# A change to a kernel

A Trainium2 kernel in raw Bass. Each change is traced through the code before it is run; then its result is given, and at the end why.

## The inputs

From the reference program:

~~~python
kernel_name = 'mk_metaformer_d1_conv_nchw256_r4_01f3b1'
~~~

The reference program's inputs, by name, type and shape:

~~~text
x: float32 [8, 64, 32, 32]
L0_conv_Wqkv: float32 [192, 64]
L0_conv_bqkv: float32 [192]
L0_conv_Wout: float32 [64, 64]
L0_conv_bout: float32 [64]
L0_ffn_Wr: float32 [64, 8]
L0_ffn_br: float32 [8]
L0_ffn_W1: float32 [8, 64, 128]
L0_ffn_b1: float32 [8, 128]
L0_ffn_W2: float32 [8, 128, 64]
L0_ffn_b2: float32 [8, 64]
L0_ffn_gamma: float32 [64]
L0_ffn_beta: float32 [64]
~~~

## The kernel

This version passes the check below. Parts that the changes do not touch are left out, as marked.

~~~python
from contextlib import ExitStack
import concourse.bass as bass
from concourse import mybir
from concourse.alu_op_type import AluOpType as ALU
F32 = mybir.dt.float32
F16 = mybir.dt.float16
BF16 = mybir.dt.bfloat16
U32 = mybir.dt.uint32
ACT = mybir.ActivationFunctionType
AX_X = mybir.AxisListType.X
P = 128
B, C, N = 8, 64, 1024
NP = B // 2
CH = N // P
G2 = 2 * CH
HALF = N // 2
HEADS = 8
D = C // HEADS
E, F = 8, 128
TOP = 2
RSQRT = 13.314428630185905
RS_A0, RS_A1, RS_A2, RS_A3 = -3.0727744284785232, 1.6324990948619877, 2.8033168883754556, 4.4108093219280375
CAPACITY = float(-(-(B * N * 5 // 4) // E))
EPS_C, EPS_T = 1e-6, 1e-5
S_U, S_W = 16.0, 64.0
_COLS = [("wT", 3 * C + E), ("wvT", C), ("woT", C), ("bk", C), ("b2T", E), ("b1T", E), ("br", E),
         ("bq", 1), ("bv", 1), ("bout", 1), ("gamma", 1), ("beta", 1)]
_CONS = [("ident", P), ("cen2", P), ("cend", P), ("mean2", 32), ("mask", C)]
_CONB = [("sel", CH * P), ("identb", P), ("cenr", C)]
def offsets(cols):
    at, out = 0, {}
    for name, n in cols:
        out[name] = (at, at + n)
        at += n
    return out, at
OFF_W, W_COLS = offsets(_COLS)
OFF_C, C_COLS = offsets(_CONS)
OFF_B, B_COLS = offsets(_CONB)
def build_program(nc, x_tok, x_cha, small, w12, consts, constb, out):
    with ExitStack() as ctx:
        def sb(name, shape, dt=F32):
            return ctx.enter_context(nc.sbuf_tensor(name, shape, dt))
        def sem(name):
            return ctx.enter_context(nc.semaphore(name))
        wsm = sb("wsm", [P, W_COLS])
        cst = sb("cst", [P, C_COLS])
        cstb = sb("cstb", [P, B_COLS], BF16)
        w12_sb = sb("w12_sb", [P, E * F])
        XT = sb("XT", [P, NP, N])
        X = sb("X", [P, NP, N])
        T = sb("T", [P, NP, N])
        UT = sb("UT", [P, NP, CH, P + 2])
        U = sb("U", [P, NP, N])
        SQ = sb("SQ", [P, 2, N])
        UF = sb("UF", [P, NP, N])
        HI = sb("HI", [P, NP, N], F16)
        LO = sb("LO", [P, NP, N], F16)
        ST = sb("ST", [P, B, N], F16)
        H = sb("H", [P, 2, 2, N])
        ZS, V, OUT = U, XT, XT
# ... lines 61 to 77 left out
        A = sb("A", [P, 2, 2, C])
# ... lines 79 to 82 left out
        RW = sb("RW", [P, 2, HALF])
# ... lines 84 to 91 left out
        RR = sb("RR", [3 * G2, 2, P], BF16)
# ... lines 93 to 96 left out
        SR = sb("SR", [P, 2, 2 * P])
# ... lines 98 to 115 left out
        def w(name, p0=0, p1=P):
            a, b = OFF_W[name]
            return wsm[p0:p1, a:b]
        def cf(name, p0=0, p1=P):
            a, b = OFF_C[name]
            return cst[p0:p1, a:b]
        def cb(name, p0=0, p1=P):
            a, b = OFF_B[name]
            return cstb[p0:p1, a:b]
        def moments(i):
            src = small_bank[0][:, 0:HALF].rearrange("p (g r) -> p g r", r=32)
            return src[:, :, 2 * E + 2 * i:2 * E + 2 * i + 2]
        def moments_of(bank):
            return bank.rearrange("p (s h q r) -> p s h q r", s=2, h=2, r=32)[:, :, :, :, 0:2]
        def by_half(ap):
            return ap.rearrange("p (q h b) -> p h q b", h=2, b=2)
        WQ, WK = slice(0, C), slice(C, 2 * C)
        pA = ctx.enter_context(nc.psum_tensor("pA", [P, N], F32))
        pB = ctx.enter_context(nc.psum_tensor("pB", [P, N], F32))
        pC = ctx.enter_context(nc.psum_tensor("pC", [P, N], F32))
        pS = ctx.enter_context(nc.psum_tensor("pS", [P, HALF], F32))
        pM = ctx.enter_context(nc.psum_tensor("pM", [P, HALF], F32))
        ut, tt = pA, pA
        cv = [[pC[:, 0:HALF], pC[:, HALF:N]], [pS[:, :], pB[:, HALF:N]]] * 2
        rb = [[pB[:, HALF:N], pA[:, HALF:N]], [pS[:, :], pM[:, :]], [pC[:, 0:HALF], pC[:, HALF:N]], [pS[:, :], pM[:, :]]]
        h_ps, y_ps = [pA, pB], pC
        G1 = P + 2
        small_bank = [pS, pB]
        def pair_view(ap):
            return ap.rearrange("p (l c) -> p l c", l=2)
        ps_g = [q[:, 0:2 * G1] for q in small_bank]
        ps_p1 = [pair_view(q[:, 260:388]) for q in small_bank]
        ps_vb = [pair_view(q[:, 0:128]) for q in small_bank]
        ps_s = [pair_view(q[:, 128:256]) for q in small_bank]
        ps_aw = pB[:, 0:HALF]
        ps_b1, ps_mt, ps_cb = ps_p1, ps_vb, [q[:, 388:392] for q in small_bank]
        ps_w1 = [pM[:, :], pB[:, HALF:N]]
        ps_w2 = [pC[:, 0:HALF // 2], pC[:, HALF:HALF + HALF // 2]]
        ps_st, ps_sc = pM, [pS, pB]
        ps_rt3 = [q[0:3 * G2, 0:P // 2].bitcast(BF16) for q in (pS, pS, pS, pB)]
        rb3 = [[pS[:, :], pS[:, :]]] * (NP - 1) + [[pB[:, HALF:N], pA[:, HALF:N]]]
        ps_lg = [pM, pA[:, 0:HALF]]
        s_cst, s_cstb, s_wsm, s_w1, s_w2 = sem("s_cst"), sem("s_cstb"), sem("s_wsm"), sem("s_w1"), sem("s_w2")
        s_uf = [sem(f"s_uf{i}") for i in range(B)]
        s_xt = [sem(f"s_xt{p}") for p in range(NP)]
        s_xh = [[sem(f"s_xh{p}{h}") for h in range(2)] for p in range(2)]
        s_x = [sem(f"s_x{p}") for p in range(NP)]
        s_ut = [sem(f"s_ut{p}") for p in range(NP)]
        s_fin = [sem(f"s_fin{i}") for i in range(2 * NP)]
        s_st = [sem(f"s_st{p}") for p in range(NP + 1)]
        s_out = [sem(f"s_out{p}") for p in range(NP)]
        names = ("ones wz iota onesm brzz brz wrz wrd w1f wcp wcv bvz bvd gram gs tb u p1 p1s s_ps sms exs a_sb b1 b1s mt mts "
                 "cbs conv t sq2 sqz msq st sr w1p w1h w1l w2p w2v pow1 tt bt sc red2 pow2 rb hi lo lgm lg lr rexp1 rexp2 "
                 "half_tanh rx1 rx2 rx3 wkd top w1g "
                 "g2 b1d c2d mm1 gelu mm2 zs sq3 row3 rw3 mom3 red3 pow3 s3 rt3 rr3 rb3 vv tbeta dve pool").split()
        s = {n: sem("s_" + n) for n in names}
        block = ctx.enter_context(nc.Block())
        def split3(engine, link, b, n, src, done):
            to = slice(b, b + n)
            link(engine.tensor_copy(R3[:, to, 0, :], src))
            engine.tensor_tensor(rd[:, to, :], src, R3[:, to, 0, :], ALU.subtract)
            link(engine.tensor_tensor(R3[:, to, 1, :], src, R3[:, to, 0, :], ALU.subtract))
            engine.tensor_tensor(R3[:, to, 2, :], rd[:, to, :], R3[:, to, 1, :], ALU.subtract).then_inc(done, 1)
        def add_residual(engine, queue, p, h):
            queue.wait_ge(s["vv"], 2 * p + h + 1)
            queue.wait_ge(s["tbeta"], p + 1)
            cols = slice(h * HALF, (h + 1) * HALF)
            engine.tensor_tensor(OUT[:, p, cols], V[:, p, cols], T[:, p, cols], ALU.add).then_inc(s_fin[2 * p + h], 1)
        @block.sync
        def _(sp):
            for p in range(2):
                sp.dma_start(XT[:, p, 0:HALF], x_tok[:, p, 0:HALF]).then_inc(s_xh[p][0], 16)
            sp.dma_start(wsm[:, :], small).then_inc(s_wsm, 16)
            for p in range(2, NP):
                sp.dma_start(XT[:, p, :], x_tok[:, p, :]).then_inc(s_xt[p], 16)
            for p in range(NP):
                for b in range(2):
                    sp.dma_start(X[0:C, p, b * HALF:(b + 1) * HALF],
                                 x_cha[b * C:(b + 1) * C, p, 0:HALF]).then_inc(s_x[p], 16)
            for b in range(2):
                cols = slice(b * HALF, (b + 1) * HALF)
                for half, src, done in ((0, HI, s["hi"]), (1, LO, s["lo"])):
                    sp.wait_ge(done, b + 1)
                    for h in range(2):
                        sp.dma_start(ST[half * C:(half + 1) * C, b, h * HALF:(h + 1) * HALF],
                                     src[h * C:(h + 1) * C, 0, cols]).then_inc(s_st[b], 16)
            for p in range(1, NP):
                for half, src, done in ((0, HI, s["hi"]), (1, LO, s["lo"])):
                    sp.wait_ge(done, 2 * p + 2)
                    for h in range(2):
                        sp.dma_start(ST[half * C:(half + 1) * C, 2 * p:2 * p + 2, h * HALF:(h + 1) * HALF],
                                     src[h * C:(h + 1) * C, p, :].rearrange("c (b n) -> c b n", b=2)
                                     ).then_inc(s_st[p + 1], 16)
            for p in range(NP):
                for b in range(2):
                    sp.wait_ge(s_fin[2 * p + b], 1)
                    for h in range(2 if p < NP - 1 else 1):
                        sp.dma_start(out[b * C:(b + 1) * C, p, h * HALF:(h + 1) * HALF],
                                     OUT[h * C:(h + 1) * C, p, b * HALF:(b + 1) * HALF]).then_inc(s_out[p], 16)
            for p in range(NP):
                sp.wait_ge(s_out[p], 64)
        @block.scalar
        def _(act):
            for p in range(2):
                act.dma_start(XT[:, p, HALF:N], x_tok[:, p, HALF:N]).then_inc(s_xh[p][1], 16)
            act.dma_start(cst[:, :], consts).then_inc(s_cst, 16)
            for part, done in ((0, s_w1), (1, s_w2)):
                for h in range(2):
                    act.dma_start(w12_sb[h * C:(h + 1) * C, part * HALF:(part + 1) * HALF],
                                  w12[part * C:(part + 1) * C, h * HALF:(h + 1) * HALF]).then_inc(done, 16)
            act.dma_start(cstb[:, :], constb).then_inc(s_cstb, 16)
            for p in range(NP):
                for b in range(2):
                    act.dma_start(X[C:P, p, b * HALF:(b + 1) * HALF],
                                  x_cha[b * C:(b + 1) * C, p, HALF:N]).then_inc(s_x[p], 16)
            def evac_gram(g):
                act.wait_ge(s["gram"], g + 1)
                nc.scalar.copy(Gs[:, g, :], ps_g[g]).then_inc(s["gs"], 1)
            def evac_u(p):
                act.wait_ge(s["tb"], p + 1)
                nc.scalar.copy(U[:, p, :], ut[:, :]).then_inc(s["u"], 1)
            def softmax_exp(g):
                act.wait_ge(s["sms"], g + 1)
                for l in range(2):
                    last = nc.scalar.activation(Ex[:, g, l, :], sm[:, g, l, :], ACT.Exp, bias=nmx[:, g, l:l + 1],
                                                accum_out=ssum[:, g, 0, l:l + 1])
                last.then_inc(s["exs"], 1)
            def evac_b1(g):
                act.wait_ge(s["b1"], g + 1)
                nc.scalar.copy(B1s[:, g, :, :], ps_b1[g]).then_inc(s["b1s"], 1)
            def evac_mt(g):
                act.wait_ge(s["mt"], g + 1)
                nc.scalar.copy(MTs[:, 2 * g:2 * g + 2, :], ps_mt[g]).then_inc(s["mts"], 1)
            def split_w1(h):
                act.wait_ge(s["w1p"], h + 1)
                src = ps_w1[h].rearrange("p (e f) -> p e f", f=F)
                e = slice(h * E // 2, (h + 1) * E // 2)
                nc.scalar.mul(w1hl[:, e, 0, :], src, S_W).then_inc(s["w1h"], 1)
                nc.scalar.mul(w1f[:, h * HALF:(h + 1) * HALF], ps_w1[h], S_W).then_inc(s["w1f"], 1)
            def evac_scores(p):
                act.wait_ge(s["st"], p + 1)
                if p >= 2:
                    act.wait_ge(s["sc"], p - 1)
                nc.scalar.copy(SR[:, p % 2, :], ps_st[:, 0:2 * P]).then_inc(s["sr"], 1)
            def square_means():
                act.wait_ge(s["sc"], 2)
                nc.scalar.activation(msq[:, :].rearrange("p (g h) -> p g h", h=2), moments(0),
                                     ACT.Square).then_inc(s["msq"], 1)
            def square_t(p, b):
                act.wait_ge(s["t"], 2 * p + b + 1)
                cols = slice(b * HALF, (b + 1) * HALF)
                nc.scalar.activation(UF[:, p, cols], T[:, p, cols], ACT.Square).then_inc(s["sq2"], 1)
            def round_hi(p, b):
                act.wait_ge(s_uf[2 * p + b], 1)
                cols = slice(b * HALF, (b + 1) * HALF)
                nc.scalar.copy(HI[:, p, cols], UF[:, p, cols]).then_inc(s["hi"], 1)
            def add_beta(p):
                nc.scalar.activation(T[:, p, :], T[:, p, :], ACT.Identity, bias=w("beta")).then_inc(s["tbeta"], 1)
            act.wait_ge(s["wcp"], 1)
            nc.scalar.mul(wTc[:, WQ], ps_aw[:, 0:C], D ** -0.5)
            nc.scalar.copy(wTc[:, C:3 * C], ps_aw[:, C:3 * C])
            nc.scalar.mul(bqs[:, :], w("bq"), D ** -0.5)
            nc.scalar.copy(b2c[:, :], ps_aw[:, 260:260 + E])
            act.wait_ge(s["sqz"], 1)
            for h in range(2):
                nc.scalar.copy(wrbd[h * C:(h + 1) * C, h * E:(h + 1) * E],
                               ps_aw[h * C:(h + 1) * C, 3 * C:3 * C + E]).then_inc(s["wrd"], 1)
            nc.scalar.copy(wvc[:, :], ps_aw[:, 300:300 + C]).then_inc(s["wcv"], 1)
            act.wait_ge(s["bvz"], 1)
            act.wait_ge(s_wsm, 16)
            for b in range(2):
                nc.scalar.copy(bvbd[b * C:(b + 1) * C, b:b + 1], w("bv", b * C, (b + 1) * C)).then_inc(s["bvd"], 1)
            evac_u(0)
            evac_gram(0)
            split_w1(0)
# ... lines 291 to 315 left out
            for h in range(2):
                nc.scalar.copy(w2c[:, h * HALF // 2:(h + 1) * HALF // 2], ps_w2[h]).then_inc(s["w2v"], 1)
            nc.scalar.activation(gtab[:, :], w("bout"), ACT.Gelu)
            act.wait_ge(s["rx2"], 1)
            nc.scalar.activation(rx[:, 1, :], rx[:, 0, :], ACT.Tanh, scale=0.5).then_inc(s["rexp2"], 1)
            round_hi(1, 0)
            def half_tanh():
                act.wait_ge(s["rx3"], 1)
                nc.scalar.activation(rsm[:, 7, :], rsm[:, 6, :], ACT.Tanh, scale=0.5).then_inc(s["half_tanh"], 1)
            def first_expert(k, b):
                act.wait_ge(s["top"], 1)
                return nc.scalar.value_load(i8[0:1, b, k:k + 1], min_val=0, max_val=E - 1)
            def gelu_bias(p, k, b):
                if p == 0:
                    return w("b1T")[:, bass.ds(first_expert(k, b), 1)]
                act.wait_ge(s["b1d"], k + 1)
                return b1s[:, k, 2 * p + b:2 * p + b + 1]
            def gelu(p, k, b):
                step = TOP * p + k
                bias = gelu_bias(p, k, b)
                act.wait_ge(s["mm1"], 2 * step + b + 1)
                if step >= 2:
                    act.wait_ge(s["mm2"], step - 1)
                nc.scalar.activation(H[:, step % 2, b, :], h_ps[b][:, :], ACT.Gelu, bias=bias,
                                     scale=1.0 / (S_U * S_W)).then_inc(s["gelu"], 1)
            def square_z(p):
                act.wait_ge(s["mm2"], TOP * (p + 1))
                act.wait_ge(s["c2d"], 1)
                if p >= 2:
                    act.wait_ge(s["row3"], p - 1)
                for n, b in enumerate((1, 0)):
                    if n:
                        act.wait_ge(s["zs"], 2 * p + 1)
                    cols = slice(b * HALF, (b + 1) * HALF)
                    nc.scalar.activation(SQ[:, p % 2, cols], y_ps[:, cols], ACT.Square,
                                         bias=c2[:, 2 * p + b:2 * p + b + 1]).then_inc(s["sq3"], 1)
            def evac_rows3(p):
                act.wait_ge(s["row3"], p + 1)
                if p >= 2:
                    act.wait_ge(s["mom3"], p - 1)
                nc.scalar.copy(RW[:, p % 2, 0:HALF // 2], pM[:, 0:HALF // 2]).then_inc(s["rw3"], 1)
            for step in range(TOP * NP):
                p, k = step // TOP, step % TOP
                if k == 1 and p >= 1:
                    square_z(p - 1)
                gelu(p, k, 0)
                if k == 1 and p >= 1:
                    evac_rows3(p - 1)
                if step == 0:
                    half_tanh()
                gelu(p, k, 1)
                if step == 0:
                    round_hi(1, 1)
                elif step + 1 < NP:
                    for b in range(2):
                        round_hi(step + 1, b)
                if k == 1:
                    add_beta(p)
            square_z(NP - 1)
            evac_rows3(NP - 1)
            for b in range(2):
                act.wait_ge(s_fin[2 * NP - 2 + b], 1)
                act.dma_start(out[b * C:(b + 1) * C, NP - 1, HALF:N],
                              OUT[C:P, NP - 1, b * HALF:(b + 1) * HALF]).then_inc(s_out[NP - 1], 16)
        @block.gpsimd
        def _(pool):
            count = [0]
            def link(ins):
                count[0] += 1
                ins.then_inc(s["pool"], 1)
                pool.wait_ge(s["pool"], count[0])
            nc.gpsimd.memset(wz[:, :], 1.0).then_inc(s["wz"], 1)
            nc.gpsimd.memset(UT[:, :, :, 0:P + 2:P + 1], 1.0).then_inc(s["ones"], 1)
            nc.gpsimd.memset(bvbd[:, :], 0.0).then_inc(s["bvz"], 1)
            def low(p, b):
                pool.wait_ge(s["hi"], 2 * p + b + 1)
                cols = slice(b * HALF, (b + 1) * HALF)
                nc.gpsimd.tensor_tensor(LO[:, p, cols], UF[:, p, cols], HI[:, p, cols],
                                        ALU.subtract).then_inc(s["lo"], 1)
            def low_w1(h):
                pool.wait_ge(s["w1f"], h + 1)
                e = slice(h * E // 2, (h + 1) * E // 2)
                nc.gpsimd.tensor_tensor(w1hl[:, e, 1, :],
                                        w1f[:, h * HALF:(h + 1) * HALF].rearrange("p (e f) -> p e f", f=F),
                                        w1hl[:, e, 0, :], ALU.subtract).then_inc(s["w1l"], 1)
            def load_expert(p, k, b):
                return nc.gpsimd.value_load(i8[0:1, 2 * p + b, k:k + 1], min_val=0, max_val=E - 1)
            def gather_w1(p, k, b, expert):
                if p >= 2:
                    pool.wait_ge(s["mm1"], 2 * TOP * (p - 1))
                nc.gpsimd.tensor_copy(w1g[:, p % 2, k, b, :, :], w1hl[:, bass.ds(expert, 1), :, :]).then_inc(s["w1g"], 1)
            def load_experts(p):
                pool.wait_ge(s["top"], min(p + 1, 3))
                experts = [[load_expert(p, k, b) for b in range(2)] for k in range(TOP)]
                for k in range(TOP):
                    for b in range(2):
                        gather_w1(p, k, b, experts[k][b])
                return experts
            def gather_w2(p, experts):
                if p >= 2:
                    pool.wait_ge(s["mm2"], TOP * (p - 1))
                for k in range(TOP):
                    for b in range(2):
                        nc.gpsimd.tensor_tensor(w2g[:, p % 2, b, k, :], w2c[:, bass.ds(experts[k][b] * C, C)],
                                                wk[:, 2 * p + b, k:k + 1].broadcast_to([P, C]),
                                                ALU.mult).then_inc(s["g2"], 1)
            nc.gpsimd.memset(wrbd[:, :], 0.0).then_inc(s["sqz"], 1)
            nc.gpsimd.memset(sqbd[:, :], 0.0).then_inc(s["sqz"], 1)
            nc.gpsimd.memset(brz[:, :], 0.0).then_inc(s["brzz"], 1)
            nc.gpsimd.memset(ones_m[:, :], 1.0 / (S_U * N)).then_inc(s["onesm"], 1)
            for e in range(E):
                nc.gpsimd.memset(iota[:, e:e + 1], float(e)).then_inc(s["iota"], 1)
            pool.wait_ge(s["sqz"], 2)
            pool.wait_ge(s["iota"], E)
            for h in range(2):
                nc.gpsimd.memset(wrbd[h * C:(h + 1) * C, 2 * E + h:2 * E + h + 1], C ** -0.5).then_inc(s["wrz"], 1)
                nc.gpsimd.memset(sqbd[h * C:(h + 1) * C, 2 * E + 2 + h:2 * E + 3 + h], 1.0).then_inc(s["wrz"], 1)
                pool.wait_ge(s["wrz"], 2 * h + 2)
            pool.wait_ge(s_wsm, 16)
            pool.wait_ge(s["brzz"], 1)
            nc.gpsimd.tensor_copy(brz[:, :].rearrange("p (b k e) -> p b k e", b=4, e=E)[:, :, 0, :],
                                  w("br").unsqueeze(1).broadcast_to([P, 4, E])).then_inc(s["brz"], 1)
            pool.wait_ge(s["a_sb"], 1)
            low_w1(0)
# ... lines 440 to 476 left out
        def _(dve):
            count = [0]
            def link(ins, between=None):
                count[0] += 1
                ins.then_inc(s["dve"], 1)
                if between:
                    between()
                dve.wait_ge(s["dve"], count[0])
# ... lines 485 to 490 left out
                link(nc.vector.scalar_tensor_tensor(out=q, in0=t, scalar=RS_A0, in1=t, op0=ALU.add,
                                                    op1=ALU.mult), between)
                link(nc.vector.scalar_tensor_tensor(out=t, in0=q, scalar=RS_A2, in1=t, op0=ALU.add,
                                                    op1=ALU.add), between)
                link(nc.vector.scalar_tensor_tensor(out=t, in0=q, scalar=RS_A1, in1=t, op0=ALU.add,
                                                    op1=ALU.mult), between)
                nc.vector.scalar_tensor_tensor(out=out, in0=t, scalar=RS_A3, in1=y, op0=ALU.add,
                                               op1=ALU.mult).then_inc(done, 1)
            def token_stats(p, j):
                if p < 2 and j % (CH // 2) == 0:
                    dve.wait_ge(s_xh[p][j // (CH // 2)], 16)
                if p >= 2 and j == 0:
                    dve.wait_ge(s_xt[p], 16)
                return nc.vector.bn_stats(bst[:, p, j, :], XT[:, p, j * P:(j + 1) * P].rearrange("p (b c) -> p c b", b=2))
            def square_sums(st, p, n):
                return st[:, p:p + n, :, :].rearrange("p n j (h s) -> p (n j) h s", s=3)[:, :, :, 2]
            def rstd1(p, n, between=None):
                cols = slice(p * G2, (p + n) * G2)
                link(nc.vector.tensor_scalar(v1[:, cols].rearrange("p (k h) -> p k h", h=2), square_sums(bst, p, n),
                                             RSQRT / C, RSQRT * EPS_C, ALU.mult, ALU.add), between)
                rsqrt(v1[:, cols], n * G2, rt1[:, p:p + n, :].rearrange("p n k -> p (n k)"), s["pow1"], between, p * G2)
            def scale1(p):
                dve.wait_ge(s["pow1"], p // 2 + 1)
                for j0 in (0, CH // 2):
                    j1 = j0 + CH // 2
                    nc.vector.tensor_tensor(
                        UT[:, p, j0:j1, 1:P + 1].rearrange("p j (b c) -> p j b c", b=2),
                        XT[:, p, j0 * P:j1 * P].rearrange("p (j b c) -> p j b c", b=2, c=C),
                        rt1[:, p, 2 * j0:2 * j1].rearrange("p (j b) -> p j b", b=2).unsqueeze(3)
                        .broadcast_to([P, CH // 2, 2, C]), ALU.mult).then_inc(s_ut[p], 1)
            def att_p1(g):
                dve.wait_ge(s["p1"], g + 1)
                bk = w("bk").unsqueeze(1).broadcast_to([P, 2, C])
                link(nc.vector.scalar_tensor_tensor(out=vbs[:, g, 0, :, :], in0=bk, scalar=float(N), in1=ps_vb[g],
                                                    op0=ALU.mult, op1=ALU.add))
                for l in range(2):
                    last = nc.vector.scalar_tensor_tensor(
                        out=p1s[:, g, l, :], in0=w("bk"), scalar=Gs[:, g, l * G1:l * G1 + 1], in1=ps_p1[g][:, l, :],
                        op0=ALU.mult, op1=ALU.add)
                last.then_inc(s["p1s"], 1)
                link(nc.vector.scalar_tensor_tensor(out=vbs[:, g, 1, :, :], in0=vbs[:, g, 0, :, :],
                                                    scalar=bqs[:, 0:1],
                                                    in1=cf("mask").unsqueeze(1).broadcast_to([P, 2, C]),
                                                    op0=ALU.mult, op1=ALU.add))
            def att_scores(g):
                dve.wait_ge(s["s_ps"], g + 1)
                link(nc.vector.tensor_tensor(sm[:, g, :, :], vbs[:, g, 1, :, :], ps_s[g], ALU.add))
                nc.vector.tensor_reduce(nmx[:, g, :], sm[:, g, :, :], AX_X, ALU.max, negate=True).then_inc(s["sms"], 1)
            def att_probs(g):
                dve.wait_ge(s["exs"], g + 1)
                link(nc.vector.reciprocal(ssum[:, g, 1, :], ssum[:, g, 0, :]))
                nc.vector.tensor_tensor(A[:, g, :, :], Ex[:, g, :, :],
                                        ssum[:, g, 1, :].unsqueeze(2).broadcast_to([P, 2, C]),
                                        ALU.mult).then_inc(s["a_sb"], 1)
            def att_bias(g):
                dve.wait_ge(s["mts"], g + 1)
                nc.vector.tensor_tensor(cbs[:, 4 * g:4 * g + 4], w("bout").broadcast_to([P, 4]), ps_cb[g],
                                        ALU.add).then_inc(s["cbs"], 1)
            def residual1(p, batches=(0, 1)):
                dve.wait_ge(s["cbs"], p // 2 + 1)
                dve.wait_ge(s_x[p], 64)
                for b in batches:
                    cols, i = slice(b * HALF, (b + 1) * HALF), 2 * p + b
                    dve.wait_ge(s["conv"], i + 1)
                    nc.vector.scalar_tensor_tensor(out=T[:, p, cols], in0=cv[p][b], scalar=cbs[:, i:i + 1],
                                                   in1=X[:, p, cols], op0=ALU.add, op1=ALU.add).then_inc(s["t"], 1)
            def turned_stats(p, b):
                dve.wait_ge(s["tt"], 2 * (p - NP // 2) + b + 1)
                for j in range(b * CH // 2, (b + 1) * CH // 2):
                    last = nc.vector.bn_stats(bst2[:, p, j, :],
                                              tt[:, j * P:(j + 1) * P].rearrange("p (h c) -> p c h", h=2))
                last.then_inc(s["bt"], 1)
            def squared_stats():
                dve.wait_ge(s["sc"], 2)
                dve.wait_ge(s["msq"], 1)
                nc.vector.tensor_tensor(square_sums(bst2, 0, 2), moments(1), msq[:, :].rearrange("p (g h) -> p g h", h=2),
                                        ALU.subtract).then_inc(s["bt"], 1)
            def rstd2():
                dve.wait_ge(s["bt"], NP + 1)
                dve.wait_ge(s["pow1"], NP // 2)
                link(nc.vector.tensor_scalar(v2[:, :].rearrange("p (k h) -> p k h", h=2), square_sums(bst2, 0, NP),
                                             RSQRT / (C * S_U ** 2), RSQRT * EPS_T / S_U ** 2, ALU.mult, ALU.add))
                rsqrt(v2[:, :], NP * G2, r2[:, :, :].rearrange("p n k -> p (n k)"), s["pow2"])
            def weigh_scores(g):
                dve.wait_ge(s["sc"], 2 * g + 2)
                dve.wait_ge(s["pow2"], 1)
                for p in range(2 * g, 2 * g + 2):
                    src = ps_sc[g][:, p % 2 * 2 * P:(p % 2 + 1) * 2 * P].rearrange("p (j r) -> p j r", r=32)[:, :, 0:2 * E]
                    last = nc.vector.tensor_tensor(sw[:, p * P:(p + 1) * P].rearrange("p (j h e) -> p j h e", h=2, e=E),
                                                   src.rearrange("p j (h e) -> p j h e", h=2),
                                                   r2[:, p, :].rearrange("p (j h) -> p j h", h=2).unsqueeze(3)
                                                   .broadcast_to([P, CH, 2, E]), ALU.mult)
                last.then_inc(s["lgm"], 1)
            def read_logits(g):
                dve.wait_ge(s["lg"], g + 1)
                return nc.vector.reduce_sum(rout[:, 0, 4 * g * E:(4 * g + 4) * E].rearrange("p (b e) -> p b e", e=E),
                                            ps_lg[g][:, 0:2 * P].rearrange("p (b k e) -> p b e k", b=4, e=E),
                                            AX_X)
            def normal2(p, b):
                i = 2 * p + b
                dve.wait_ge(s["rb"], i + 1)
                cols = slice(b * HALF, (b + 1) * HALF)
                nc.vector.tensor_tensor(UF[:, p, cols], T[:, p, cols], rb[p][b], ALU.mult).then_inc(s_uf[i], 1)
            for p in range(2):
                for j in range(CH):
                    last = token_stats(p, j)
            link(last)
            rstd1(0, 2)
            scale1(0)
            scale1(1)
            for p in range(2, NP):
                for j in range(CH):
                    last = token_stats(p, j)
            link(last)
            rstd1(2, 2)
            scale1(2)
            att_p1(0)
            scale1(3)
            att_scores(0)
            att_probs(0)
            att_p1(1)
# ... lines 612 to 630 left out
            dve.wait_ge(s["lr"], 1)
            def be(ap):
                return ap.rearrange("p (b e) -> p b e", e=E)
            def over_e(ap):
                return ap.unsqueeze(2).broadcast_to([P, B, E])
            link(nc.vector.tensor_reduce(rsm[:, 0, :], be(rout[:, 0, :]), AX_X, ALU.max))
            nc.vector.tensor_tensor(be(rout[:, 1, :]), be(rout[:, 0, :]), over_e(rsm[:, 0, :]),
# ... lines 638 to 648 left out
            def largest(i):
                return nc.vector.max(m8[:, i, :], rout[:, 3, i * E:(i + 1) * E])
            def indices(i):
                return nc.vector.max_index(i8[:, i, :], m8[:, i, :], rout[:, 3, i * E:(i + 1) * E])
            largest(0)
            link(largest(1), lambda: (largest(2), largest(3)))
# ... lines 655 to 709 left out
            def evac_z(p):
                dve.wait_ge(s["mm2"], TOP * (p + 1))
                for b in range(2):
                    if b:
                        dve.wait_ge(s["sq3"], 2 * p + 1)
                    cols, i = slice(b * HALF, (b + 1) * HALF), 2 * p + b
                    nc.vector.tensor_scalar(ZS[:, p, cols], y_ps[:, cols], c2[:, i:i + 1], w("gamma"),
                                            ALU.add, ALU.mult).then_inc(s["zs"], 1)
            def rstd3(p):
                dve.wait_ge(s["mom3"], p + 1)
                pm = moments_of(pM)
                nc.vector.tensor_scalar(by_half(v3[:, p, :]), pm[:, 0], RSQRT, RSQRT * EPS_T, ALU.mult,
                                        ALU.add).then_inc(s["red3"], 1)
                dve.wait_ge(s["red3"], p + 1)
                if p == 0:
                    dve.wait_ge(s["pow2"], 1)
                else:
                    dve.wait_ge(s["pow3"], p)
                rsqrt(v3[:, p, :], G2, r3[:, p, :], s["pow3"])
            def rows3(p):
                dve.wait_ge(s["rt3"], p + 1)
                if p >= 2:
                    dve.wait_ge(s["rb3"], 2 * (p - 1))
                nc.vector.tensor_copy(RR[:, p % 2, :], ps_rt3[p]).then_inc(s["rr3"], 1)
            def scale_z(p, h):
                dve.wait_ge(s["rb3"], 2 * p + h + 1)
                cols = slice(h * HALF, (h + 1) * HALF)
                nc.vector.tensor_tensor(V[:, p, cols], ZS[:, p, cols], rb3[p][h], ALU.mult).then_inc(s["vv"], 1)
# ... lines 738 to 758 left out
        def _(pe):
            mm = nc.tensor.matmul
            def half(ap, b):
                return ap[b * C:(b + 1) * C]
            def gram(p):
                g, l = p // 2, p % 2
                pe.wait_ge(s["ones"], 1)
                pe.wait_ge(s_ut[p], 1)
                for j in range(CH):
                    if j == CH // 2:
                        pe.wait_ge(s_ut[p], 2)
                    last = mm(ps_g[g][:, l * G1:(l + 1) * G1], UT[:, p, j, 1:P + 1], UT[:, p, j, :],
                              start=(j == 0), stop=(j == CH - 1))
                if l:
                    last.then_inc(s["gram"], 1)
            def transpose_u(p):
                pe.wait_ge(s_ut[p], 2)
                if p >= 1:
                    pe.wait_ge(s["u"], p)
                for j in range(CH):
                    last = nc.tensor.transpose(ut[:, j * P:(j + 1) * P], UT[:, p, j, 1:P + 1], cf("ident"))
                last.then_inc(s["tb"], 1)
            def att_p1(g):
                pe.wait_ge(s["gs"], g + 1)
                for l in range(2):
                    for b in range(2):
                        c0 = l * G1 + 1 + b * C
                        mm(half(ps_p1[g][:, l, :], b), half(Gs[:, g, c0:c0 + C], b), half(wTc[:, WK], b),
                           start=True, stop=True)
                        last = mm(half(ps_vb[g][:, l, :], b), half(Gs[:, g, l * G1:l * G1 + 1], b).broadcast_to([C, C]),
                                  half(wTc[:, WK], b), start=True, stop=True)
                last.then_inc(s["p1"], 1)
            def att_s(g):
                pe.wait_ge(s["p1s"], g + 1)
                for l in range(2):
                    for b in range(2):
                        last = mm(half(ps_s[g][:, l, :], b), half(wTc[:, WQ], b), half(p1s[:, g, l, :], b),
                                  start=True, stop=True)
                last.then_inc(s["s_ps"], 1)
            def att_b1(g):
                pe.wait_ge(s["a_sb"], g + 1)
                for l in range(2):
                    for b in range(2):
                        last = mm(half(ps_b1[g][:, l, :], b), half(A[:, g, l, :], b), half(w("woT"), b),
                                  start=True, stop=True)
                last.then_inc(s["b1"], 1)
            def att_mt(g):
                pe.wait_ge(s["b1s"], g + 1)
                for l in range(2):
                    for b in range(2):
                        mm(half(ps_mt[g][:, l, :], b), half(wvc[:, :], b), half(B1s[:, g, l, :], b),
                           start=True, stop=True)
                pe.wait_ge(s["bvd"], 2)
                for l in range(2):
                    for h in range(2):
                        last = mm(half(ps_cb[g][:, 2 * l:2 * l + 2], h), B1s[:, g, l, :], bvbd[:, :],
                                  start=True, stop=True)
                last.then_inc(s["mt"], 1)
            def conv(p, b):
                pe.wait_ge(s["mts"], p // 2 + 1)
                pe.wait_ge(s["u"], p + 1)
                if p == 1:
                    pe.wait_ge(s["cbs"], 1)
                elif p >= 2:
                    pe.wait_ge(s["t"], 2 * (p - 2) + b + 1)
                for h in range(2):
                    last = mm(half(cv[p][b], h), half(MTs[:, p, :], b),
                              half(U[:, p, h * HALF:(h + 1) * HALF], b), start=True, stop=True)
                last.then_inc(s["conv"], 1)
            def turn_t(p, b):
                pe.wait_ge(s["t"], 2 * p + b + 1)
                if p == NP // 2:
                    pe.wait_ge(s["u"], NP)
                else:
                    pe.wait_ge(s["bt"], b + 1)
                for j in range(b * CH // 2, (b + 1) * CH // 2):
                    last = nc.tensor.transpose(tt[:, j * P:(j + 1) * P], T[:, p, j * P:(j + 1) * P], cf("ident"))
                last.then_inc(s["tt"], 1)
            def scores(p):
                pe.wait_ge(s["t"], 2 * p + 2)
                if p == 0:
                    pe.wait_ge(s["wrd"], 2)
                    pe.wait_ge(s["wrz"], 4)
                    pe.wait_ge(s["w1f"], 2)
                else:
                    pe.wait_ge(s["sr"], p)
                for q in range(4):
# ... lines 846 to 850 left out
            def squares(p):
                pe.wait_ge(s["sq2"], 2 * p + 2)
                for q in range(4):
                    chunks = UF[:, p, :].rearrange("p (b q n) -> p q b n", b=2, q=4)[:, q]
                    last = mm(ps_st[32 * q:32 * (q + 1), 0:2 * P].rearrange("p (b n) -> p b n", b=2), sqbd[:, :], chunks,
                              start=False, stop=True)
                last.then_inc(s["st"], 1)
            def turn_scores(p):
                pe.wait_ge(s["sr"], p + 1)
                pe.wait_ge(s["cbs"], p // 2 + 1)
                pe.wait_ge(s["mts"], p // 2 + 1)
                if p == 0:
                    pe.wait_ge(s["t"], 2 * NP - 1)
                for b in range(2):
                    at = (p % 2 * 2 + b) * P
                    last = nc.tensor.transpose(ps_sc[p // 2][:, at:at + P], SR[:, p % 2, b * P:(b + 1) * P], cf("ident"))
                last.then_inc(s["sc"], 1)
            def moment_rows(bank, k, src):
                for q in range(4):
                    last = mm(bank[32 * q:32 * (q + 1), k * 256:(k + 1) * 256], cf("mean2"),
                              src[:, q * 256:(q + 1) * 256], start=True, stop=True)
                return last
            def moment_columns(bank, n, rw, done):
                for k in range(n):
                    last = nc.tensor.transpose(bank[:, k * P:(k + 1) * P], rw[:, k * P:(k + 1) * P], cf("ident"))
                last.then_inc(done, 1)
            def turn(dst, l):
                return nc.tensor.transpose(dst, R3[:, l, :, :].rearrange("p k g -> p (k g)"), cb("identb"))
            def spread(dst, j0, n, p):
                for k in range(n):
                    j = j0 + k
                    last = mm(dst[:, k * P:(k + 1) * P], cb("sel")[0:3 * G2, j * P:(j + 1) * P],
                              RR[:, p % 2, :], start=True, stop=True)
                return last
            def spread2(p, b):
                pe.wait_ge(s["pow2"], 1)
                if p == 0:
                    pe.wait_ge(s["t"], 2 * NP)
                    pe.wait_ge(s["bt"], NP + 1)
                elif p == 1:
                    pe.wait_ge(s["lgm"], 1)
                    pe.wait_ge(s["rx1"], 1)
                elif p == 2:
                    pe.wait_ge(s["w2v"], 2)
                else:
                    pe.wait_ge(s_uf[2 + b], 1)
                for k in range(CH // 2):
                    for h in range(2):
                        i = 2 * (b * CH // 2 + k) + h
                        last = mm(half(rb[p][b][:, k * P:(k + 1) * P], h), r2[:, p, i:i + 1].broadcast_to([P, C]),
                                  cf("ident"), start=True, stop=True)
                last.then_inc(s["rb"], 1)
            def bias_logits(g):
                pe.wait_ge(s["brz"], 1)
                if g == 0:
                    pe.wait_ge(s["sr"], NP)
                else:
                    pe.wait_ge(s["bt"], NP + 1)
                mm(ps_lg[g][:, 0:2 * P], cf("ident"), brz[:, :], start=True, stop=False)
            def logits(g):
                cols = slice(2 * g * P, (2 * g + 2) * P)
                pe.wait_ge(s["lgm"], g + 1)
                pe.wait_ge(s["onesm"], 1)
                mm(ps_lg[g][:, 0:2 * P], ones_m[:, :], sw[:, cols], start=False, stop=True).then_inc(s["lg"], 1)
            def spread3(p, h):
                pe.wait_ge(s["rr3"], p + 1)
                if 2 * p + h >= 1 and p < NP - 1:
                    pe.wait_ge(s["vv"], 2 * p + h)
                spread(rb3[p][h], h * CH // 2, CH // 2, p).then_inc(s["rb3"], 1)
            def centre_w1():
                pe.wait_ge(s_w1, 32)
                pe.wait_ge(s["wcv"], 1)
                for h in range(2):
                    mm(ps_w1[h], half(cf("cend"), h), half(w12_sb[:, 0:HALF], h), start=True,
                       stop=True).then_inc(s["w1p"], 1)
            def centre_w2():
                pe.wait_ge(s_w2, 32)
                pe.wait_ge(s["t"], 2 * NP - 2)
                for e in range(E // 2):
                    for h in range(2):
                        last = mm(ps_w2[h][:, e * C:(e + 1) * C], half(w12_sb[:, HALF + e * F:HALF + (e + 1) * F], h),
                                  half(cf("cend"), h)[:, 0:C], start=True, stop=True)
                last.then_inc(s["w2p"], 1)
            def warm_up(n):
                pe.wait_ge(s["wz"], 1)
                for _ in range(n):
                    mm(pM[:, :], wz[:, 0:P], wz[:, :], start=True, stop=True)
            warm_up(20)
            pe.wait_ge(s_cst, 16)
            pe.wait_ge(s_wsm, 16)
            mm(ps_aw[:, 0:3 * C + E], cf("cen2"), w("wT"), start=True, stop=True)
            mm(ps_aw[:, 260:260 + E], cf("cen2"), w("b2T"), start=True, stop=True)
            for b in range(2):
                last = mm(half(ps_aw[:, 300:300 + C], b), half(w("wvT"), b), half(cf("cend"), b)[:, 0:C],
                          start=True, stop=True)
            last.then_inc(s["wcp"], 1)
            warm_up(5)
            gram(0)
            transpose_u(0)
            gram(1)
            centre_w1()
            att_p1(0)
            transpose_u(1)
            gram(2)
            att_s(0)
            gram(3)
            transpose_u(2)
            att_p1(1)
            att_b1(0)
            att_s(1)
            att_mt(0)
            transpose_u(3)
            for b in range(2):
                conv(0, b)
            att_b1(1)
            for b in range(2):
                conv(1, b)
            att_mt(1)
            scores(0)
            for b in range(2):
                conv(2, b)
            squares(0)
            for b in range(2):
                conv(3, b)
            scores(1)
            turn_t(2, 0)
            squares(1)
            turn_t(2, 1)
            turn_scores(0)
            turn_t(3, 0)
            turn_scores(1)
            turn_t(3, 1)
            scores(2)
            turn_scores(2)
            scores(3)
            turn_scores(3)
            bias_logits(0)
            bias_logits(1)
            spread2(0, 0)
            logits(0)
            logits(1)
            spread2(0, 1)
            centre_w2()
            for b in range(2):
                spread2(1, b)
            for b in range(2):
                spread2(2, b)
            pe.wait_ge(s["w1h"], 2)
            pe.wait_ge(s["w1l"], 2)
            def first_up(b):
                pe.wait_ge(s["top"], 1)
                expert = nc.tensor.value_load(i8[0:1, b, 0:1], min_val=0, max_val=E - 1)
                pe.wait_ge(s_st[b], 64)
                for a in range(2):
                    for h in range(2):
                        cols = slice(h * HALF, (h + 1) * HALF)
                        last = mm(h_ps[b][:, cols], w1hl[:, bass.ds(expert, 1), a, :], ST[:, b, cols],
                                  start=(a == 0), stop=(a == 1))
                last.then_inc(s["mm1"], 1)
            def up(step, b):
                p, k = step // TOP, step % TOP
                pe.wait_ge(s["w1g"], 2 * step + b - 1)
                pe.wait_ge(s["gelu"], 2 * (step - 1) + b + 1)
                for n, (a, src, done) in enumerate(((0, HI, s["hi"]), (1, HI, s["hi"]), (0, LO, s["lo"]))):
                    if k == 0 and n != 1:
                        pe.wait_ge(done, 2 * p + b + 1)
                    for h in range(2):
                        last = mm(h_ps[b][:, h * HALF:(h + 1) * HALF],
                                  w1g[h * C:(h + 1) * C, p % 2, k, b, a, :],
                                  src[h * C:(h + 1) * C, p, b * HALF:(b + 1) * HALF],
                                  start=(n == 0), stop=(n == 2))
                last.then_inc(s["mm1"], 1)
            def residual3(p):
                if p == 0:
                    pe.wait_ge(s_uf[4], 1)
                    pe.wait_ge(s_uf[5], 1)
                if p >= 1:
                    pe.wait_ge(s["zs"], 2 * p)
                    pe.wait_ge(s["sq3"], 2 * p)
                pe.wait_ge(s_st[p + 1 if p else 1], 64)
                for b in range(2):
                    for h in range(2):
                        mm(half(y_ps[:, b * HALF:(b + 1) * HALF], h), cb("cenr"),
                           ST[:, 2 * p + b, h * HALF:(h + 1) * HALF], start=True, stop=False)
            def down(step, b):
                p, k = step // TOP, step % TOP
                pe.wait_ge(s["gelu"], 2 * step + b + 1)
                pe.wait_ge(s["g2"], 2 * step + b + 1)
                for h in range(2):
                    last = mm(half(y_ps[:, b * HALF:(b + 1) * HALF], h), w2g[:, p % 2, b, k, :],
                              H[:, step % 2, b, h * HALF:(h + 1) * HALF],
                              start=False, stop=(k == TOP - 1))
                if b == 1:
                    last.then_inc(s["mm2"], 1)
            def keep_awake_at_end(n):
                for _ in range(n):
                    mm(h_ps[0][:, 0:HALF], cb("identb"), cb("sel")[:, 0:HALF], start=True, stop=True)
            def rows3(p):
                pe.wait_ge(s["sq3"], 2 * p + 2)
                if p >= 1:
                    pe.wait_ge(s["red3"], p)
                else:
                    pe.wait_ge(s_uf[6], 1)
                    pe.wait_ge(s_uf[7], 1)
                moment_rows(pM, 0, SQ[:, p % 2, :]).then_inc(s["row3"], 1)
            def columns3(p):
                pe.wait_ge(s["rw3"], p + 1)
                moment_columns(pM, 2, RW[:, p % 2, :], s["mom3"])
            def turn3(p):
                pe.wait_ge(s["s3"], p + 1)
                if 1 <= p < NP - 1:
                    pe.wait_ge(s["vv"], 2 * p)
                turn(ps_rt3[p], p % 2).then_inc(s["rt3"], 1)
# ... lines 1064 to 1076 left out
            for step in range(3, TOP * NP + 4):
# ... lines 1078 to 1099 left out
                if not odd and 0 <= (step - 4) // TOP < NP:
                    if step >= TOP * NP:
                        keep_awake_at_end(7 if step == TOP * NP else 9)
                    turn3((step - 4) // TOP)
def kernel(x, L0_conv_Wqkv, L0_conv_bqkv, L0_conv_Wout, L0_conv_bout, L0_ffn_Wr, L0_ffn_br, L0_ffn_W1, L0_ffn_b1,
# ... lines 1105 to 1109 left out
    def twice(a):
        a = np.asarray(a)
        return np.concatenate([a, a], axis=0)
    def rows(a):
        return np.broadcast_to(np.asarray(a)[None, :], (P, a.shape[0]))
    wqkv, bqkv, wout = np.asarray(L0_conv_Wqkv), np.asarray(L0_conv_bqkv), np.asarray(L0_conv_Wout)
    parts = {
# ... lines 1117 to 1128 left out
    x_tok = np.ascontiguousarray(np.asarray(x).reshape(NP, 2, C, CH, P).transpose(4, 0, 3, 1, 2).reshape(P, NP, N))
    x_cha = np.ascontiguousarray(np.asarray(x).reshape(NP, P, N).transpose(1, 0, 2))
    eye = np.eye(C, dtype=np.float32)
    cen = eye - np.float32(1.0 / C)
# ... lines 1133 to 1149 left out
    nc = bacc.Bacc("TRN2", target_bir_lowering=False, num_devices=1)
    arrays = {"x_tok_dram": x_tok, "x_cha_dram": x_cha, "small_dram": small, "w12_dram": w12,
              "consts_dram": consts, "constb_dram": constb}
    args = [nc.dram_tensor(n, a.shape, mybir.dt.from_np(a.dtype), kind="ExternalInput").ap()
            for n, a in arrays.items()]
    args.append(nc.dram_tensor("out_dram", (P, NP, N), F32, kind="ExternalOutput").ap())
    build_program(nc, *args)
    r = run_bass_kernel_spmd(nc, [arrays], core_ids=[0])
    got = np.asarray(r.results[0]["out_dram"])
    return np.ascontiguousarray(got.transpose(1, 0, 2)).reshape(B, C, 32, 32)
~~~

## The check

Each version is built for the chip and then run in the instruction-level simulator with its race detector on. The run must end, and the outputs must be finite and agree with the reference within bounds. A version can fail by a data race, a semaphore race, a deadlock, NaN or inf, wrong values, a read of memory that it has not written, or a refusal by the build. The simulator fills memory that was never written with NaN and refuses most reads of bytes that still belong to an earlier tile.

## Change 1, to the kernel above

~~~diff
--- before.py
+++ after.py
@@ -176,6 +176,15 @@
             engine.tensor_tensor(rd[:, to, :], src, R3[:, to, 0, :], ALU.subtract)
             link(engine.tensor_tensor(R3[:, to, 1, :], src, R3[:, to, 0, :], ALU.subtract))
             engine.tensor_tensor(R3[:, to, 2, :], rd[:, to, :], R3[:, to, 1, :], ALU.subtract).then_inc(done, 1)
+        def both_halves(ap):
+            return ap.rearrange("c (h n) -> h c n", h=2)
+        def load_x(queue, p, b):
+            queue.dma_start(X[:, p, b * HALF:(b + 1) * HALF],
+                            both_halves(x_cha[b * C:(b + 1) * C, p, :])).then_inc(s_x[p], 16)
+        def store(queue, p, b):
+            queue.wait_ge(s_fin[2 * p + b], 1)
+            queue.dma_start(both_halves(out[b * C:(b + 1) * C, p, :]),
+                            OUT[:, p, b * HALF:(b + 1) * HALF]).then_inc(s_out[p], 16)
         def add_residual(engine, queue, p, h):
             queue.wait_ge(s["vv"], 2 * p + h + 1)
             queue.wait_ge(s["tbeta"], p + 1)
@@ -189,9 +198,7 @@
             for p in range(2, NP):
                 sp.dma_start(XT[:, p, :], x_tok[:, p, :]).then_inc(s_xt[p], 16)
             for p in range(NP):
-                for b in range(2):
-                    sp.dma_start(X[0:C, p, b * HALF:(b + 1) * HALF],
-                                 x_cha[b * C:(b + 1) * C, p, 0:HALF]).then_inc(s_x[p], 16)
+                load_x(sp, p, 0)
             for b in range(2):
                 cols = slice(b * HALF, (b + 1) * HALF)
                 for half, src, done in ((0, HI, s["hi"]), (1, LO, s["lo"])):
@@ -207,13 +214,10 @@
                                      src[h * C:(h + 1) * C, p, :].rearrange("c (b n) -> c b n", b=2)
                                      ).then_inc(s_st[p + 1], 16)
             for p in range(NP):
-                for b in range(2):
-                    sp.wait_ge(s_fin[2 * p + b], 1)
-                    for h in range(2 if p < NP - 1 else 1):
-                        sp.dma_start(out[b * C:(b + 1) * C, p, h * HALF:(h + 1) * HALF],
-                                     OUT[h * C:(h + 1) * C, p, b * HALF:(b + 1) * HALF]).then_inc(s_out[p], 16)
+                for b in range(2 if p < NP - 1 else 1):
+                    store(sp, p, b)
             for p in range(NP):
-                sp.wait_ge(s_out[p], 64)
+                sp.wait_ge(s_out[p], 32)
         @block.scalar
         def _(act):
             for p in range(2):
@@ -225,9 +229,7 @@
                                   w12[part * C:(part + 1) * C, h * HALF:(h + 1) * HALF]).then_inc(done, 16)
             act.dma_start(cstb[:, :], constb).then_inc(s_cstb, 16)
             for p in range(NP):
-                for b in range(2):
-                    act.dma_start(X[C:P, p, b * HALF:(b + 1) * HALF],
-                                  x_cha[b * C:(b + 1) * C, p, HALF:N]).then_inc(s_x[p], 16)
+                load_x(act, p, 1)
             def evac_gram(g):
                 act.wait_ge(s["gram"], g + 1)
                 nc.scalar.copy(Gs[:, g, :], ps_g[g]).then_inc(s["gs"], 1)
@@ -373,10 +375,7 @@
                     add_beta(p)
             square_z(NP - 1)
             evac_rows3(NP - 1)
-            for b in range(2):
-                act.wait_ge(s_fin[2 * NP - 2 + b], 1)
-                act.dma_start(out[b * C:(b + 1) * C, NP - 1, HALF:N],
-                              OUT[C:P, NP - 1, b * HALF:(b + 1) * HALF]).then_inc(s_out[NP - 1], 16)
+            store(act, NP - 1, 1)
         @block.gpsimd
         def _(pool):
             count = [0]
@@ -548,7 +547,7 @@
                                         ALU.add).then_inc(s["cbs"], 1)
             def residual1(p, batches=(0, 1)):
                 dve.wait_ge(s["cbs"], p // 2 + 1)
-                dve.wait_ge(s_x[p], 64)
+                dve.wait_ge(s_x[p], 32)
                 for b in batches:
                     cols, i = slice(b * HALF, (b + 1) * HALF), 2 * p + b
                     dve.wait_ge(s["conv"], i + 1)
~~~

### Trace

1. Hunks in diff order.
 - Helpers: `both_halves` views `[C, N]` DRAM rows as `[2, C, HALF]`. `load_x` issues one DMA into `X[:, p, b*HALF:(b+1)*HALF]` and raises `s_x[p]` by 16. `store` waits on `s_fin[2p+b]` and issues one DMA from `OUT` to `out`, raising `s_out[p]` by 16.
 - SP loads: two DMAs into `X[0:C, p]` become `load_x(sp, p, 0)`.
 - SP stores: nested `b`, `h` loops become `store(sp, p, b)`, with b = 0 only at p = 3. The final wait on `s_out[p]` goes from 64 to 32.
 - ACT loads: two DMAs into `X[C:P, p]` become `load_x(act, p, 1)`.
 - ACT tail: two half-partition stores become `store(act, NP - 1, 1)`.
 - DVE: `residual1` waits `s_x[p]` at 32 instead of 64.

2. Load source addresses. `x_cha` is built as `reshape(NP, P, N).transpose(1, 0, 2)`, so it has shape (128, 4, 1024) and row b*64+c is channel c of batch b within pair p. For b = 1, p = 2 the slice is rows 64..127, shape [64, 1024]. `"c (h n) -> h c n", h=2` gives [2, 64, 512]: h steps 512 elements, c steps one row of 4*1024 elements, and n steps 1. All of this stays inside the tensor.

3. Does that order match the destination? `X[:, 2, 512:1024]` is [128, 512]. Walked in order, element (h, c, n) is number (h*64+c)*512+n, which is partition h*64+c, column 512+n. The old code put columns 0..511 of batch b into `X[0:C]` (SP) and columns 512..1023 into `X[C:P]` (ACT), both at `b*HALF`. Partition 5 receives c = 5, h = 0, and partition 69 receives c = 5, h = 1, exactly as before. b = 0 and p = 0 or 3 only change the base. The bytes agree.

4. Does the new view break the rule that an SBUF access takes its partitions from dim 0 alone? The Trainium skill's DMA page warns of SBUF patterns whose later dims step partitions. Here the SBUF side is `X[:, p, ...]` or `OUT[:, p, ...]`, with dim 0 covering 128 partitions and one run of 512 fp32 inside each row. Only the DRAM side is split in three, which is where that page places such blocking. The mis-addressing case does not arise.

5. Are ranks [128, 512] and [2, 64, 512] accepted in one `dma_start`? Both hold 65536 elements, and each inner run is 2048 bytes. The other printed DMAs give both sides equal shapes, for instance the `ST` copies with `"c (b n) -> c b n"`. No printed line shows either a refusal or an acceptance of unequal ranks. The Trainium skill does speak of an engine count k dividing both slowest dims, which treats the two sides' patterns as separate: 128 and 2 give k = 2. That slows the transfer. It leaves the completion count at 16, since the sequencer supplies the other 14. This remains a builder question and not a fault in the addresses.

6. Counts on `s_x[p]`. Before, SP added 2*16 and ACT 2*16, making 64. Now `load_x(sp, p, 0)` adds 16 and `load_x(act, p, 1)` adds 16, making 32 for each of p = 0..3. Could 32 be reached early? The maximum is 32, so meeting it needs both full completions, whichever queue finishes first. `dve.wait_ge(s_x[p], 32)` therefore covers both column halves. For `residual1(p, batches=...)` that handles only one batch, the wait still demands both. No printed consumer of `X` or `s_x` is left on the old value.

7. Do the two loads overlap each other? SP writes columns 0..511 over all partitions, and ACT writes 512..1023. They are disjoint. `X` has its own `sb` allocation, and `ZS, V, OUT = U, XT, XT` does not include it. `T` is the output of `residual1`, so the printed code writes nothing else into `X` and the first read follows the wait.

8. Do the stores preserve the readiness condition? `add_residual` computes `OUT[:, p, cols]` with cols at h*HALF on all 128 partitions, then `.then_inc(s_fin[2 * p + h], 1)`. `store(queue, p, b)` reads exactly `OUT[:, p, b*HALF:(b+1)*HALF]` after `queue.wait_ge(s_fin[2 * p + b], 1)`. The increment rides on the writing instruction, so it is a completion. For p = 0, b = 1 the wait is on `s_fin[1]`; for p = 3, b = 0 SP waits on `s_fin[6]`, and ACT waits on `s_fin[7]`. ACT no longer waits on `s_fin[6]`, and no longer reads those columns.

9. Output layout. Old: `out[b*C + c, p, h*HALF + n]` from `OUT[h*C + c, p, b*HALF + n]`. New: the destination view (h, c, n) is taken against source partition h*64+c. Partition 127, b = 1 goes to row 64+63, columns 512..1023, as before. Across (p, b) the DRAM regions are distinct rows or distinct p, so the SP and ACT writes at p = 3 touch rows 0..63 and 64..127 respectively. There is no repeated element and no conflict.

10. Counts on `s_out`. For p = 0, 1, 2, SP issues two stores, 32. For p = 3, SP issues one and ACT one, 32. The last SP loop waits 32 on each, so it waits for the ACT DMA too. Can SP block the ACT store? SP's waits at p = 3 are `s_fin[6]` and then the totals, and ACT's store needs only `s_fin[7]`, which comes from a residual addition. Neither the removed ACT wait nor the smaller loop creates a cycle. Before, SP also waited on `s_fin[7]`; that need is now carried by ACT's store and the count 32.

11. Names. `load_x` and `store` are defined after `block` and before the engine bodies, beside `split3`. `out` inside `store` is the argument of `build_program`; the parameter name in `rsqrt` (partly left out) does not rebind it. `s_fin`, `s_out`, `s_x` exist before use. The loop variable `half` in the SP body does not reach `both_halves`.

12. Neighbours on the queues. On SP the `X` loads sit after the `XT` loads and before the `HI`/`LO` copies, as before. On ACT they follow the `cstb` load and precede `evac_u`. No compute wait was removed. HWDGE descriptor counts are about 128 per DMA over 2 engines, far below 65,535.

13. Weighing. Every address, count and order closes. The riskiest new access is the store `both_halves(out[...])` from `OUT[:, p, ...]`, ordered by `queue.wait_ge(s_fin[2 * p + b], 1)` and drained by `sp.wait_ge(s_out[p], 32)`. What remains open is whether the builder pairs a rank-3 DRAM view with a rank-2 SBUF view of equal size. The forecast is that the version passes, with a build refusal as the main alternative.

Verdict before the run: it passes the check (chance of passing: 72 in 100).

### Result

The version failed with a data race.

~~~text
RaceCondition: Single-core race (core 0)
READ(cstb) without proper synchronization with prior op WRITE(cstb) that updates s_cstb to 16, but this READ only waited on s_cstb >= 0. The prior op is SDMA packets on HWDGE queue of Activation (qActDynamicHW) engines 0,1,2,3,4,5,6,7,8,9,10,11,12,13,14,15 (#7 on engine 0).
Prior Instruction I-118 : ACT DMACopy out=[dt.bfloat16@cstb_set:[[1216, 128], [1, 1216]]] in=[dt.bfloat16@constb_dram_set:[[1216, 128], [1, 1216]]] queue=qActDynamicHW mode=Copy oob_is_err=True cce_op=AluOpType.bypass single_packet=False ant_dge_precooked=True  update:S[s_cstb]+=16
Current Instruction I-1698 :  PE Matmult wait:S[s_st1]>=64 out=[dt.float32@pC_set:[[1024, 64], [1, 512]]] in=[dt.float16@ST_set:[[8192, 128], [1, 512]], dt.bfloat16@cstb_set+1152:[[1216, 128], [1, 64]]] start_tensor_calc=True stop_tensor_calc=False tile_size=(128, 64) tile_position=(0, 0) 
~~~

## Why change 1 failed

Another version passed the same check. Against the failing version:

~~~diff
--- before.py
+++ after.py
@@ -996,6 +996,7 @@
                 spread2(2, b)
             pe.wait_ge(s["w1h"], 2)
             pe.wait_ge(s["w1l"], 2)
+            pe.wait_ge(s_cstb, 16)
             def first_up(b):
                 pe.wait_ge(s["top"], 1)
                 expert = nc.tensor.value_load(i8[0:1, b, 0:1], min_val=0, max_val=E - 1)
~~~

The read is `cb("cenr")` in `residual3` (likely its first matmul: output `pC`, offset 1152, wait `s_st1`). No printed PE line waits on `s_cstb`; the message reports `s_cstb >= 0`.

In the passing kernel the cover was indirect. ACT issued `cstb`, then the X loads on the same queue. PE's `s["t"]` waits follow DVE's `residual1`, which waited for the full `s_x[p]`. Each old X load had slowest dims 64 and 64, so k = 16. By the Trainium skill's DMA page, each engine's semaphore write lands only after all earlier writes from that engine. Full X completion on 16 engines therefore also proved `cstb` on engines 0 to 15.

`both_halves` makes the DRAM side [2, 64, 512]. The largest k ≤ 16 dividing 2 and 128 is 2, on HWDGE the lowest-numbered engines, 0 and 1. The sequencer posts the other 14 increments at once. `s_x[p] >= 32` now says nothing about `cstb` on engines 2 to 15. That link is likely, since the message names no X load.

The added `pe.wait_ge(s_cstb, 16)` stands before `first_up` and, in PE order, before the flagged read. It cures the race, because 16 means all data landed. By the same page the order is missing on a chip too; whether `cstb` would arrive late there is not run.

The trace in hindsight. Step 5 held the decisive number. It derived "128 and 2 give k = 2" and concluded only "That slows the transfer. It leaves the completion count at 16". It assumed the engine count affects speed alone, and did not ask what the old 16-engine completion had been proving about earlier DMAs on the ACT queue. Step 12 noted that the X loads "follow the `cstb` load", then said "No compute wait was removed". That is true, since the ACT wait on `s_fin[6]` that step 8 records as dropped guarded only a store. It does not settle the matter: an ordering of `cstb` before the PE reads was lost although every wait that had carried it was still in the code. Step 13 is therefore false where it says "Every address, count and order closes", and it looked for the main risk in the store when the lost order came from the X loads.

No step visited the readers of `cstb`. Looking for `cb(` in the PE code finds `residual3`, `turn`, `spread` and `keep_awake_at_end`, and no printed wait on `s_cstb`. The DMA page's warning that completion is not FIFO per issuing engine would then have exposed the gap.

The builder question left open in steps 5 and 13 is settled for this run: the program was built and reached the race check. The addresses and the counts of 32 raised no complaint; the version with the added wait passes with them.

To carry over. When a change alters the slowest dimension of an HWDGE load, recompute k and check which earlier DMAs on that queue were ordered only by its completion on all their engines. Start with every loaded buffer whose own semaphore the reader never waits on.
